# A change to a kernel

A Trainium2 kernel in raw Bass for eight cores. Each change is traced through the code before it is run; then its result is given, and at the end why.

## The inputs

From the reference program:

~~~python
kernel_name = 'mk_sandwich_d1_jaxref_1024_7ab660'
~~~

The reference program's inputs, by name, type and shape, before any split over the cores:

~~~text
L0_attn_x: float32 [8, 2048, 1024]
L0_attn_Wq: float32 [1024, 1024]
L0_attn_bq: float32 [1024]
L0_attn_Wk: float32 [1024, 1024]
L0_attn_bk: float32 [1024]
L0_attn_Wv: float32 [1024, 1024]
L0_attn_bv: float32 [1024]
L0_attn_Wo: float32 [1024, 1024]
L0_attn_bo: float32 [1024]
L0_ffn_ln1_g: float32 [1024]
L0_ffn_ln1_b: float32 [1024]
L0_ffn_ln2_g: float32 [1024]
L0_ffn_ln2_b: float32 [1024]
L0_ffn_Wq: float32 [1024, 1024]
L0_ffn_bq: float32 [1024]
L0_ffn_Wk: float32 [1024, 1024]
L0_ffn_bk: float32 [1024]
L0_ffn_Wv: float32 [1024, 1024]
L0_ffn_bv: float32 [1024]
L0_ffn_Wp: float32 [1024, 1024]
L0_ffn_bp: float32 [1024]
L0_ffn_gate_W: float32 [1024, 8]
L0_ffn_gate_b: float32 [8]
L0_ffn_exp_W1: float32 [8, 1024, 4096]
L0_ffn_exp_b1: float32 [8, 4096]
L0_ffn_exp_W2: float32 [8, 4096, 1024]
L0_ffn_exp_b2: float32 [8, 1024]
~~~

## The kernel

This version passes the check below. Parts that the changes do not touch are left out, as marked.

~~~python
import numpy as np
import ml_dtypes
from contextlib import ExitStack
import concourse.bass as bass
import concourse.mybir as mybir
from concourse.alu_op_type import AluOpType as OP
import concourse.bass_utils as bass_utils
F32 = mybir.dt.float32
BF16 = mybir.dt.bfloat16
I32 = mybir.dt.int32
AF = mybir.ActivationFunctionType
AX = mybir.AxisListType
D = 1024
T = 2048
NT = 16
NKC = 8
NPAIR = 8
NE = 8
LN_EPS = 1e-5
# ... lines 20 to 26 stand in the diff
    if _s < 3:
        GROUPS += [("T", 0, _s + 1, 0, 4)]
GROUPS += [("B", 0, 0, 0, 2), ("O", 0, 0, 0, 8), ("O", 0, 1, 0, 8), ("T", 1, 0, 0, 4), ("O", 0, 2, 0, 8), ("T", 1, 1, 0, 4)]
HEAD1 = [("K", 1, 0, 0, 4), ("O", 0, 3, 0, 2), ("K", 1, 0, 4, 4), ("O", 0, 3, 1, 2), ("V", 1, 0, 0, 4),
         ("O", 0, 3, 2, 2), ("O", 0, 3, 3, 2), ("V", 1, 0, 4, 4), ("Q", 1, 0, 0, 8)]
# ... lines 32 to 40 left out
DONE = {}
# ... lines 42 to 44 left out
    DONE[_k, _a, _s] = _n
    DONE[_k, _a, _s, _i] = _n
N_GROUP = _n
BESIDE = {(0, 0): [("K", 0, 1), ("V", 0, 1), ("Q", 0, 1), ("T", 0, 2)],
# ... lines 49 to 54 left out
          (1, 3): [("O", 1, 1), ("T", 2, 0), ("L", 2, 0), ("O", 1, 2), ("T", 2, 1), ("L", 2, 1)]}
TAIL = [("O", 1, 3), ("T", 2, 2), ("L", 2, 2), ("T", 2, 3), ("L", 2, 3)]
COUNT = {"K": 8, "V": 8, "Q": 8, "O": 8, "T": 4, "B": 2, "L": 1}
STEPS = {"K": 8, "V": 8, "Q": 8, "O": 8, "T": 2, "B": 8, "L": 4}
H_SLOT = [[0, 1, 3, 4], [4, 2, 0, 1], [1, 1, 1, 1]]
Q_SLOT = [[2, 0, 1, 3], [3, 4, 2, 0]]
def share(a, qs, k):
    total = sum(COUNT[g[0]] * STEPS[g[0]] for g in BESIDE[a, qs])
# ... lines 63 to 69 stand in the diff
FAR = 1.0e6
def build_nc():
    nc = bass.Bass("TRN2", target_bir_lowering=False)
    def din(name, shape, dt=F32):
        return nc.dram_tensor(name, shape, dt, kind="ExternalInput").ap()
    x_h = din("xcore", [T, D])
    aW = {w: din("L0_attn_W" + w, [D, D]) for w in "qkvo"}
    fW = {w: din("L0_ffn_W" + w, [D, D]) for w in "qkvp"}
# ... lines 78 to 82 left out
    w1_h = din("cc_W1", [NE * 8 * 128 * 2, 2048])
    w2_h = din("cc_W2", [NE * 8 * 128 * 2, 2048])
# ... lines 85 to 87 left out
    tok_h = din("cc_tok", [128, NT], I32)
    meta0_h = din("cc_meta", [128, 2 * NTL], I32)
    upper_h = din("cc_upper", [128, 128], BF16)
    identb_h = din("cc_identb", [128, 128], BF16)
    mask_h = din("cc_mask", [128, 128], BF16)
    out_h = nc.dram_tensor("out", [T, D], F32, kind="ExternalOutput").ap()
    x1s_h = nc.dram_tensor("x1s", [T, D], F32, kind="Internal").ap()
# ... lines 95 to 102 stand in the diff
    with ExitStack() as ctx:
        def sbt(name, shape, dt):
            return ctx.enter_context(nc.sbuf_tensor(name, shape, dt))
        def psb(name, shape, dt):
            return ctx.enter_context(nc.psum_tensor(name, shape, dt))
        def sem(name):
            return ctx.enter_context(nc.semaphore(name))
# ... lines 110 to 123 left out
        WS = [None, None, None]
        for i in (0, 2, 1):
            WS[i] = sba("WS%d" % i, [128, 8192], BF16)
        SL = [sba("SL%d" % i, [128, 4096], BF16) for i in range(5)]
# ... lines 128 to 130 left out
        RB = sba("RB", [128, 512], F32)
        BOB = sba("BOB", [128, 1024], F32)
        X = [sba("X%d" % i, [128, 1024], F32) for i in range(2)]
        Y = [sba("Y%d" % i, [128, 1024], F32) for i in range(2)]
        att_ctx.close()
        exp_ctx = ExitStack()
        def sbx(name, shape, dt):
            return exp_ctx.enter_context(nc.sbuf_tensor(name, shape, dt))
        UPP = sbx("UPP", [128, 128], BF16)
        ONES = sbx("ONES", [128, 128], BF16)
        RC = sbx("RC", [128, 256], F32)
        TOK = sbx("TOK", [128, NT], I32)
        B1A = sbx("B1A", [128, 256], F32)
        OH = sbx("OH", [128, 256], F32)
        RW = sbx("RW", [128, 512], F32)
# ... lines 146 to 152 stand in the diff
        META = sbx("META", [128, 2 * NTL], I32)
        W1C = [sbx("W1C%d" % i, [128, 4096], BF16) for i in range(8)]
        W2C = [sbx("W2C%d" % i, [128, 4096], BF16) for i in range(8)]
        MID = sbx("MID", [128, 32 * 256], BF16)
        XG = [sbx("XG%d" % i, [128, 1024], BF16) for i in range(4)]
        XT = [sbx("XT%d" % i, [128, 2048], BF16) for i in range(2)]
        YS = [sbx("YS%d" % i, [128, 1024], F32) for i in range(2)]
        B2B = sbx("B2B", [128, 1024], F32)
        B1T = sbx("B1T", [128, 256], F32)
        B1V = [sbx("B1V%d" % i, [128, 32], F32) for i in range(2)]
        FX = [sbx("FX%d" % i, [128, 1024], F32) for i in range(2)]
        FU = [sbx("FU%d" % i, [128, 1024], F32) for i in range(2)]
        exp_ctx.close()
        sc = [psb("sc%d" % i, [128, 1024], F32) for i in range(2)]
        cV = psb("cV", [128, 512], F32)
# ... lines 168 to 173 stand in the diff
        bk = [PPB[:, 8:16], PPB[:, 24:32]]
        ln_g = [PPB[:, 32:40], PPB[:, 48:56]]
# ... lines 176 to 184 left out
        bvw = Y[1][:].bitcast(BF16)[:, 0:1024]
        iota8 = RC[:, 0:8]
        thr = RC[:, 8:16]
        vnum = RC[:, 16:16 + NV]
# ... lines 189 to 195 stand in the diff
        d_gw = sem("d_gw")
        d_x = [sem("d_x%d" % i) for i in range(4)]
        d_ws = [sem("d_ws%d" % i) for i in range(3)]
        d_wl = [sem("d_wl%d" % i) for i in range(3)]
        d_cw = [sem("d_cw%d" % i) for i in range(5)]
        d_bob = sem("d_bob")
        d_x1s = [sem("d_x1s0"), sem("d_x1s1")]
        d_route = sem("d_route")
        d_meta0 = sem("d_meta0")
# ... lines 205 to 210 stand in the diff
        d_xg = [sem("d_xg0"), sem("d_xg1")]
        d_w1 = [sem("d_w1_%d" % i) for i in range(8)]
        d_w2 = [sem("d_w2_%d" % i) for i in range(8)]
# ... lines 214 to 218 left out
        v_set = sem("v_set")
        v_own = sem("v_own")
# ... lines 221 to 223 left out
        v_c = sem("v_c")
# ... lines 225 to 236 left out
        t_f = sem("t_f")
        t_s = sem("t_s")
        t_c = sem("t_c")
        t_rank = sem("t_rank")
        t_xt = sem("t_xt")
        t_h = sem("t_h")
# ... lines 243 to 248 stand in the diff
        wsrc = lambda w: w.rearrange("(kc p) d -> p kc d", p=128)
        wslot = lambda i: WS[i][:].rearrange("p (kc d) -> p kc d", d=1024)
        W_K, W_V, W_Q, W_O = [0, 1], [1, 2], [2, 0], [0, 1]
# ... lines 252 to 270 stand in the diff
                q.wait_ge(v_z, 13 + sl)
# ... lines 272 to 290 stand in the diff
                    q.wait_ge(v_z, 17 + tt)
                    q.wait_ge(d_x1s[sl], 16 * (tt // 2 + 1))
                    q.dma_start(out=X[sl][:], in_=x_r[tt + 2]).then_inc(d_x[sl], 16)
            q.wait_ge(v_f, DONE["O", 0, 3])
            q.dma_start(out=BOB[:], in_=fbp_h.partition_broadcast(128)).then_inc(d_bob, 16)
            for sl in range(2):
                q.wait_ge(v_z, 31 + sl)
                q.wait_ge(d_x1s[sl], 16 * 8)
# ... lines 299 to 305 stand in the diff
                    q.wait_ge(t_c, 2 * N_UNIT)
                    q.dma_start(out=UPP[:], in_=upper_h).then_inc(d_route, 16)
# ... lines 308 to 319 stand in the diff
            q.dma_start(out=META[:], in_=meta_h.rearrange("(p t) c -> p (t c)", p=128)).then_inc(d_meta, 16)
            for tt in range(NT):
                sl = tt % 2
                if tt >= 2:
                    q.wait_ge(v_out, tt - 1)
                    q.wait_ge(d_out[sl], 16 * (tt // 2))
                q.dma_start(out=FX[sl][:], in_=x1s_r[tt]).then_inc(d_fx[sl], 16)
                if tt == 0:
                    q.wait_ge(d_add, 16 * NTL)
                q.dma_start(out=FU[sl][:], in_=u_h[tt * 128:(tt + 1) * 128, :]).then_inc(d_fu[sl], 16)
# ... lines 330 to 336 left out
        def pool(g):
            g.dma_start(out=wslot(0), in_=wsrc(aW["k"])).then_inc(d_ws[0], 16)
            g.dma_start(out=wslot(1), in_=wsrc(aW["v"])).then_inc(d_ws[1], 16)
            g.dma_start(out=wslot(2), in_=wsrc(aW["q"])).then_inc(d_ws[2], 16)
            g.dma_start(out=GWSB[:, 0:64].rearrange("p (kc j) -> p kc j", j=8),
                        in_=gw_h.rearrange("(kc p) j -> p kc j", p=128)).then_inc(d_gw, 16)
            for i, w in enumerate((aW["o"], fW["k"], fW["v"], fW["q"], fW["p"])):
                if i >= 1:
# ... lines 345 to 359 stand in the diff
                if v == 0:
                    for h in range(2):
# ... lines 362 to 377 stand in the diff
                        g.dma_start(out=W2C[c][:, h * 2048:(h + 1) * 2048],
# ... lines 379 to 388 stand in the diff
                g.indirect_dma_start(out=B2B[:], out_offset=None, in_=eb2_h,
                                     in_offset=bass.IndirectOffsetOnAxis(ap=BIX[:, v:v + 1], axis=0),
                                     bounds_check=last_expert, oob_is_err=False).then_inc(d_b2, 16)
            def gather_x(v):
                if v >= 2:
                    g.wait_ge(t_xt, 2 * (v - 1))
                for i in range(2):
                    t = 2 * v + i
                    g.indirect_dma_start(out=XG[(v % 2) * 2 + i][:], out_offset=None, in_=h2_h,
                                         in_offset=bass.IndirectOffsetOnAxis(ap=META[:, 2 * t:2 * t + 1], axis=0),
                                         bounds_check=last_token, oob_is_err=False).then_inc(d_xg[v % 2], 16)
            def add_out(v):
                for i in range(2):
# ... lines 402 to 405 left out
                    g.indirect_dma_start(out=u_h, out_offset=bass.IndirectOffsetOnAxis(ap=META[:, 2 * t:2 * t + 1], axis=0),
                                         in_=YS[i][:], in_offset=None, compute_op=OP.add).then_inc(d_add, 16)
            g.wait_ge(t_c, 2 * N_UNIT)
            g.wait_ge(t_f, DONE["Q", 1, 3])
# ... lines 410 to 413 left out
            for tt in range(NT):
                for k in range(2):
                    n = tt * 2 + k
                    g.indirect_dma_start(out=meta_h, out_offset=bass.IndirectOffsetOnAxis(ap=SLI[:, 64 + n:65 + n], axis=0),
# ... lines 418 to 431 stand in the diff
            for c in range(8):
                load_w2(0, c)
# ... lines 434 to 439 stand in the diff
                    add_out(v - 1)
                if v + 1 < NV:
# ... lines 442 to 446 left out
            add_out(NV - 1)
        def pe(t):
# ... lines 449 to 454 left out
            def closed(i):
                count[0] += 1
                i.then_inc(t_f, 1)
            def project(kind, a, s, first, n):
                hs, qsl = SL[H_SLOT[a][s]], SL[Q_SLOT[a][s]]
                if kind == "K":
                    t.wait_ge(d_ws[0] if a == 0 else d_wl[1], 16)
                    t.wait_ge(v_f, DONE["T", a, s])
                if kind == "V":
                    t.wait_ge(d_ws[1] if a == 0 else d_wl[2], 16)
                if kind == "Q":
                    t.wait_ge(d_ws[2] if a == 0 else d_wl[0], 16 if a == 0 else 32)
                if kind == "O":
                    t.wait_ge(d_wl[a], 16 * (a + 1))
                    t.wait_ge(v_c, a * 32 + (s + 1) * 8)
# ... lines 470 to 502 left out
            def bias_row(a):
                t.wait_ge(d_wl[a], 16 * (a + 1))
# ... lines 505 to 514 left out
            def logits(s):
                t.wait_ge(d_gw, 16)
                t.wait_ge(v_f, DONE["T", 2, s])
# ... lines 518 to 534 left out
            def scores(a, qs, p, kt):
# ... lines 536 to 539 left out
                if p == 0 and kt == 0:
                    t.wait_ge(v_f, DONE["Q", a, qs])
# ... lines 542 to 554 left out
            def context(a, qs, p, kt):
                nkt = 4 * qs + 4
                u = a * N_UNIT + UNIT0[qs] + p * nkt + kt
                pair = a * 32 + qs * 8 + p
                j = max(0, kt - 4 * qs)
                t.wait_ge(s_exp, u + 1)
                if kt == 0 and pair >= 1:
                    t.wait_ge(v_c, pair)
# ... lines 563 to 568 left out
                i.then_inc(t_c, 1)
            t.wait_ge(d_const, 64)
            t.wait_ge(v_set, 2)
# ... lines 572 to 574 left out
            for a in range(2):
# ... lines 576 to 579 left out
                late = []
                for qs in range(4):
                    nkt = 4 * qs + 4
# ... lines 583 to 609 left out
            def transpose_x(v):
                t.wait_ge(d_xg[v % 2], 32 * (v // 2 + 1))
                for k in range(2):
# ... lines 613 to 616 left out
                    for j in range(4):
                        kc = 4 * k + j
                        for m in range(2):
                            i = t.transpose(out=banksb[k][:, j * 256 + m * 128:j * 256 + m * 128 + 128],
                                            in_=XG[(v % 2) * 2 + m][:, kc * 128:(kc + 1) * 128], identity=identb)
                    i.then_inc(t_xt, 1)
            transpose_x(0)
            for v in range(NV):
# ... lines 625 to 631 stand in the diff
                        t.wait_ge(s_gelu, v * 32 + hc - 3)
                    elif hc >= 2 and v >= 1:
                        t.wait_ge(s_gelu, (v - 1) * 32 + 29 + hc)
                    for kc in range(NKC):
                        i = t.matmul(out=banks[hc % 4][:, 0:256], lhsT=W1C[c][:, kc * 512 + (hc % 4) * 128:kc * 512 + (hc % 4) * 128 + 128],
                                     rhs=XT[v % 2][:, kc * 256:(kc + 1) * 256], start=(kc == 0), stop=(kc == NKC - 1))
                    i.then_inc(t_h, 1)
                if v + 1 < NV:
                    transpose_x(v + 1)
                if v >= 1:
                    t.wait_ge(v_y, 4 * v)
                else:
                    t.wait_ge(v_lg, 1)
# ... lines 645 to 651 stand in the diff
                            i = t.matmul(out=banks[4 + m * 2 + ds], lhsT=MID[:, hc * 256 + m * 128:hc * 256 + m * 128 + 128],
                                         rhs=W2C[c][:, (hc % 4) * 1024 + ds * 512:(hc % 4) * 1024 + ds * 512 + 512],
                                         start=(hc == 0), stop=(hc == 31))
# ... lines 655 to 657 left out
        def dve(v):
            own = [0]
            count = [0]
            here = [-1]
            tiles = [0, 0, 0]
            def mine(i):
                own[0] += 1
                return i.then_inc(v_own, 1)
            def stats(src, half):
                if half == 0:
                    v.wait_ge(v_own, own[0])
                mine(v.bn_stats(out=bnsc[:, half * 6:half * 6 + 6], in_=src[:, half * 512:(half + 1) * 512]))
            def deviation(second=None):
                n = len(asked)
                v.wait_ge(v_own, own[0])
# ... lines 673 to 676 left out
                else:
                    mine(v.bn_aggr(out=mv[n % 2], in_=bnsc))
                    v.wait_ge(v_own, own[0])
                    mine(v.tensor_scalar(out=vw[:, 0:1], in0=mv[n % 2][:, 1:2], scalar1=LN_EPS, scalar2=None, op0=OP.add))
                    mine(v.tensor_copy(out=XM[:, second:second + 1], in_=mv[n % 2][:, 0:1]))
                    v.tensor_scalar(out=vw[:, 1:2], in0=mv[n % 2][:, 1:2], scalar1=1.0 + LN_EPS, scalar2=LN_EPS * LN_EPS,
                                    op0=OP.mult, op1=OP.add).then_inc(v_var, 1)
# ... lines 684 to 690 left out
            def normal(src, m, rr):
                n = tiles[0]
                slab = n // 4
                if slab >= 2 and n % 4 == 0:
                    a, s = (slab - 2) // 4, (slab - 2) % 4
                    v.wait_ge(t_f, DONE["T", a, s])
                    if slab >= 10:
                        v.wait_ge(d_h2, 16 * 4 * (slab - 9))
                v.wait_ge(v_own, own[0])
                v.tensor_scalar(out=Z[slab % 2][:, (n % 4) * 1024:(n % 4 + 1) * 1024], in0=src, scalar1=m, scalar2=rr,
                                op0=OP.subtract, op1=OP.mult).then_inc(v_z, 1)
                tiles[0] += 1
            def rows():
                for tt in range(NT):
                    x = XR[tt % 4]
                    v.wait_ge(d_x[tt % 4], 16 * (tt // 4 + 1))
# ... lines 707 to 716 left out
                for tt in range(NT):
# ... lines 718 to 730 left out
                    v.wait_ge(d_x[tt % 2], 16 * (4 + tt // 2 + 1))
                    v.wait_ge(v_own, own[0])
                    v.tensor_tensor(out=x[:], in0=y[:], in1=x[:], op=OP.add).then_inc(v_x1, 1)
# ... lines 734 to 746 left out
                    v.wait_ge(v_z, tiles[0])
                    mine(v.scalar_tensor_tensor(out=XM[:, tt:tt + 1], in0=XM[:, tt:tt + 1], scalar=-1.0,
# ... lines 749 to 756 stand in the diff
                    tiles[2] += 1
                    yield
# ... lines 759 to 790 left out
            def evict(kind, a, s, first, n):
# ... lines 792 to 794 left out
                if kind == "B":
                    mine(v.tensor_copy(out=bvw.rearrange("p (c j) -> p c j", j=128),
                                       in_=bv[a].unsqueeze(2).broadcast_to([128, 8, 128])))
                    v.wait_ge(v_own, own[0])
                    v.tensor_copy(out=spare, in_=bv[a][:, 0:1]).then_inc(v_bv, 1)
                for c in range(first, first + n):
# ... lines 801 to 814 left out
                    v.wait_ge(t_f, g + 1)
# ... lines 816 to 826 left out
                    if kind == "T" and a >= 1:
                        for kk in range(2):
                            kc = 2 * c + kk
# ... lines 830 to 840 left out
                    if kind == "L":
                        i = v.tensor_tensor(out=LG[:, s * 32:(s + 1) * 32].rearrange("p (t e) -> p t e", e=8),
                                            in0=f[:, 0:32].rearrange("p (t e) -> p t e", e=8),
                                            in1=GB[:].unsqueeze(1).broadcast_to([128, 4, 8]), op=OP.add)
                    i.then_inc(v_f, 1)
                    count[0] += 1
                    if kind == "O" and c % 2 == 1:
                        tiles[1] += 1
                    yield
            def work(kind, a, s, first=0, n=None):
# ... lines 851 to 862 stand in the diff
            for k in range(5):
                for n, _ in enumerate(work(*GROUPS[k][:3])):
                    if k in (1, 2, 3) and n % 4 == 3:
                        advance(1)
            for a in range(2):
                if a == 1:
                    for kind, aa, s, first, n in HEAD1:
                        for k, _ in enumerate(work(kind, aa, s, first * (2 if kind == "O" else 1), n)):
                            if k % 3 == 2:
                                advance(1)
                late = []
                for qs in range(4):
                    nkt = 4 * qs + 4
                    beside = (step for w in BESIDE[a, qs] for step in work(*w))
                    done = 0
                    for p in range(NPAIR):
                        for kt in range(nkt):
# ... lines 880 to 883 left out
                            while late and late[0][0] <= UNIT0[qs] + k:
                                divide(a, *late.pop(0)[1:])
                            while done < share(a, qs, k):
                                next(beside)
                                done += 1
                            advance(3 if qs == 0 else 2 if qs == 3 and k % 3 == 0 else 1)
                    for _ in beside:
                        pass
                for _, qs, p in late:
                    divide(a, qs, p)
            for w in TAIL:
                for k, _ in enumerate(work(*w)):
                    if w[0] == "O" and k % 2 == 1:
                        advance(1)
            def cube(x):
                return x.rearrange("p (t e) -> p t e", e=8)
            lg, oh1, oh2 = cube(LG[:]), cube(OH[:, 0:128]), cube(OH[:, 128:256])
            wk = cube(RW[:, 0:128])
            wk2 = cube(RW[:, 128:256])
            m1, m2, km = RW[:, 256:272], RW[:, 272:288], RW[:, 288:304]
# ... lines 904 to 907 left out
            v.wait_ge(t_c, 2 * N_UNIT)
            v.wait_ge(d_route, 64)
            mine(v.memset(ONES[:], 1.0))
            def choose(logits, top, hot):
                mine(v.reduce_max(out=top, in_=logits, axis=AX.X))
                v.wait_ge(v_own, own[0])
                mine(v.tensor_tensor(out=wk, in0=logits, in1=over(top), op=OP.is_equal))
                v.wait_ge(v_own, own[0])
                mine(v.scalar_tensor_tensor(out=wk, in0=wk, scalar=-16.0, in1=each(iota8), op0=OP.mult, op1=OP.add))
                v.wait_ge(v_own, own[0])
                mine(v.tensor_reduce(out=km, in_=wk, axis=AX.X, op=OP.min))
                v.wait_ge(v_own, own[0])
                mine(v.tensor_tensor(out=hot, in0=wk, in1=over(km), op=OP.is_equal))
                v.wait_ge(v_own, own[0])
            choose(lg, m1, oh1)
            mine(v.scalar_tensor_tensor(out=wk2, in0=oh1, scalar=-1.0e30, in1=lg, op0=OP.mult, op1=OP.add))
            v.wait_ge(v_own, own[0])
            choose(wk2, m2, oh2)
            mine(v.tensor_tensor(out=cube(MB[:]), in0=oh1, in1=oh2, op=OP.add))
            v.wait_ge(v_own, own[0])
# ... lines 928 to 935 left out
            v.wait_ge(v_own, own[0])
            mine(v.tensor_tensor(out=sq, in0=cnt.unsqueeze(2).broadcast_to([128, 8, 8]),
                                 in1=thr.unsqueeze(1).broadcast_to([128, 8, 8]), op=OP.is_gt))
            v.wait_ge(v_own, own[0])
            mine(v.reduce_sum(out=nb, in_=sq, axis=AX.X))
            v.wait_ge(v_own, own[0])
            for mat, dst in ((linc, bend), (lstr, bst)):
                mine(v.tensor_tensor(out=sq, in0=mat.rearrange("p (a b) -> p a b", b=8),
                                     in1=nb.unsqueeze(1).broadcast_to([128, 8, 8]), op=OP.mult))
                v.wait_ge(v_own, own[0])
                mine(v.reduce_sum(out=dst, in_=sq, axis=AX.X))
                v.wait_ge(v_own, own[0])
            s1, s2 = RW[:, 464:480], RW[:, 480:496]
            mine(v.tensor_tensor(out=wk2, in0=cube(banks[0][:, 0:128]), in1=each(bst), op=OP.add))
            v.wait_ge(v_own, own[0])
            for hot, dst in ((oh1, s1), (oh2, s2)):
                mine(v.tensor_tensor(out=wk, in0=wk2, in1=hot, op=OP.mult))
                v.wait_ge(v_own, own[0])
                mine(v.reduce_sum(out=dst, in_=wk, axis=AX.X))
                v.wait_ge(v_own, own[0])
# ... lines 956 to 958 left out
            v.wait_ge(v_own, own[0])
            mine(v.tensor_scalar(out=SLI[:, 32:64], in0=SLI[:, 0:32], scalar1=127, scalar2=None, op0=OP.bitwise_and))
            mine(v.tensor_scalar(out=SLI[:, 64:96], in0=SLI[:, 0:32], scalar1=7, scalar2=None, op0=OP.logical_shift_right))
            v.wait_ge(v_own, own[0])
            mine(v.scalar_tensor_tensor(out=SLI[:, 64:96], in0=SLI[:, 32:64], scalar=float(NTL), in1=SLI[:, 64:96],
                                        op0=OP.mult, op1=OP.add))
            v.wait_ge(s_gate, 1)
            mine(v.tensor_tensor(out=w2, in0=gex, in1=w1, op=OP.mult))
            mine(v.tensor_copy(out=MSRCF.rearrange("p (t k c) -> p t k c", k=2, c=2)[:, :, 0, 1], in_=w1))
# ... lines 968 to 974 stand in the diff
            mine(v.reduce_sum(out=ev, in_=vo, axis=AX.X))
            mine(v.memset(same, 0.0))
            v.wait_ge(v_own, own[0])
# ... lines 978 to 995 stand in the diff
                v.wait_ge(d_ust[sl], 16 * 8)
            v.wait_ge(d_h2, 16 * NT)
            v.wait_ge(v_ix, 1)
            def first_bias(n):
# ... lines 1000 to 1004 left out
                v.wait_ge(v_own, own[0])
                if n >= 2:
                    v.wait_ge(s_gelu, (n - 1) * 32)
                v.reduce_sum(out=B1V[n % 2][:], in_=b1t, axis=AX.X).then_inc(v_b1, 1)
            def tokens(n):
                for k in range(2):
# ... lines 1011 to 1013 left out
                    for j in range(4):
                        kc = 4 * k + j
# ... lines 1016 to 1021 left out
            for n in range(NV):
# ... lines 1023 to 1026 left out
                for m in range(2):
# ... lines 1028 to 1030 left out
                    for ds in range(2):
                        v.wait_ge(t_y, n * 8 + 8)
                        v.tensor_tensor(out=YS[m][:, ds * 512:(ds + 1) * 512], in0=banks[4 + m * 2 + ds],
                                        in1=B2B[:, ds * 512:(ds + 1) * 512], op=OP.add).then_inc(v_y, 1)
                    v.wait_ge(v_y, 2 * tl + 2)
                    v.tensor_scalar(out=YS[m][:], in0=YS[m][:], scalar1=METAF[:, 2 * tl + 1:2 * tl + 2], scalar2=None,
                                    op0=OP.mult).then_inc(v_ys, 1)
            here[0] = 2 * N_UNIT
            for tt in range(NT):
                sl = tt % 2
                v.wait_ge(d_fu[sl], 16 * (tt // 2 + 1))
# ... lines 1042 to 1046 left out
                v.wait_ge(d_fx[sl], 16 * (tt // 2 + 1))
                v.wait_ge(v_own, own[0])
                v.tensor_tensor(out=FX[sl][:], in0=FX[sl][:], in1=FU[sl][:], op=OP.add).then_inc(v_out, 1)
        def act(s):
            own = [0]
            def mine(i):
                own[0] += 1
                return i.then_inc(s_own, 1)
            answers = [0]
            def answer(u):
                while answers[0] < len(asked):
                    n = answers[0]
                    ask, use, tile = asked[n]
                    if u < min(ask + 2, use):
                        return
                    s.wait_ge(v_var, n + 1)
                    if n >= 1:
                        s.wait_ge(s_rd, n)
                    if tile is None:
                        mine(s.activation(out=lnv[:, 0:1], in_=mv[n % 2][:, 1:2], func=AF.Ln, bias=EPS))
                        s.wait_ge(s_own, own[0])
                        s.activation(out=rd[n % 2], in_=lnv[:, 0:1], func=AF.Exp, scale=-0.5).then_inc(s_rd, 1)
                    else:
                        mine(s.activation(out=lnv, in_=vw, func=AF.Ln))
# ... lines 1071 to 1079 stand in the diff
                        for kt in range(nkt):
                            u = a * N_UNIT + UNIT0[qs] + p * nkt + kt
                            j = max(0, kt - 4 * qs)
                            s.wait_ge(t_s, u + 1)
                            if u >= RING:
                                s.wait_ge(t_c, u - RING + 1)
# ... lines 1086 to 1092 stand in the diff
            mine(s.activation(out=RW[:, 496:512], in_=RW[:, 320:336], func=AF.Ln, bias=1.0))
            s.wait_ge(s_own, own[0])
            s.activation(out=RW[:, 336:352], in_=RW[:, 496:512], func=AF.Exp, scale=-1.0).then_inc(s_gate, 1)
            for n in range(NV):
# ... lines 1097 to 1106 left out
        def _(eng):
            pe(eng)
        @block.vector
        def _(eng):
            dve(eng)
        @block.scalar
        def _(eng):
            act(eng)
        @block.gpsimd
        def _(eng):
            pool(eng)
        @block.sync
        def _(eng):
# ... lines 1120 to 1122 left out
def kernel(**inputs):
# ... lines 1124 to 1137 left out
    w1 = f32("L0_ffn_exp_W1").reshape(NE, 8, 128, 8, 512).transpose(0, 3, 2, 1, 4)
    shared["cc_W1"] = np.ascontiguousarray(w1).reshape(NE * 8 * 256, 2048)
    w2 = f32("L0_ffn_exp_W2").reshape(NE, 8, 4, 128, 1024).transpose(0, 1, 3, 2, 4)
    shared["cc_W2"] = np.ascontiguousarray(w2).reshape(NE * 8 * 256, 2048)
    shared["cc_b1"] = np.ascontiguousarray(f32("L0_ffn_exp_b1").reshape(NE, 32, 128).transpose(2, 1, 0)).reshape(128, 256)
    rc = np.zeros((128, 256), np.float32)
    rc[:, 0:8] = np.arange(8)
# ... lines 1145 to 1154 stand in the diff
    meta[:, :, 0] = TRASH + np.arange(128)[:, None]
    shared["cc_meta"] = meta.reshape(128, 2 * NTL)
    shared["cc_upper"] = np.triu(np.ones((128, 128), np.float32), 1).astype(ml_dtypes.bfloat16)
# ... lines 1158 to 1169 left out
~~~

## The check

Each version is built for the chip and then run in the instruction-level simulator with its race detector on. The run must end, and the outputs must be finite and agree with the reference within bounds. A version can fail by a data race, a semaphore race, a deadlock, NaN or inf, wrong values, a read of memory that it has not written, or a refusal by the build. The simulator fills memory that was never written with NaN and refuses most reads of bytes that still belong to an earlier tile. The race detector takes semaphore waits and drains, with what follows from them, as order. Queue order serves between TensorE's matmuls and transposes, except in the row-tile case below; on another engine it does not order a compute instruction's write after an earlier compute instruction's read, whatever the distance. It also counts as data races, when nothing orders them, two engines on one PSUM bank and 32-partition quadrant, reads included; two matmuls from different row tiles of one tiling mode into one bank and quadrant; and two Pool instructions in which different Q7 cores both read or both write the same 16 partitions, the cores being counted from each operand's start partition. A wait on an engine's compute instruction covers its earlier compute instructions. Most reads of SBUF or PSUM bytes last written under another tensor's name are refused, padding included.

## Change 1, to the kernel above

~~~diff
--- before.py
+++ after.py
@@ -20,7 +20,8 @@
 NEG = -1.0e9
 UNIT0 = [0, 32, 96, 192]
 N_UNIT = 320
-RING = 6
+FIRST = 44
+RING = 7
 GROUPS = [("T", 0, 0, 0, 4), ("K", 0, 0, 0, 8), ("V", 0, 0, 0, 8), ("Q", 0, 0, 0, 8), ("T", 0, 1, 0, 4)]
 for _s in (1, 2, 3):
     GROUPS += [("K", 0, _s, 0, 8), ("V", 0, _s, 0, 8), ("Q", 0, _s, 0, 8)]
@@ -63,7 +64,7 @@
     units = 8 * (4 * qs + 4) - 4
     return min(total, total * (k + 1) // units)
 def context_step(i):
-    return max(i + 2, 4 + i // 2)
+    return max(i + 2, 5 + i // 2)
 NV = 23
 NTL = 2 * NV
 TRASH = T
@@ -95,8 +96,8 @@
     u_h = nc.dram_tensor("u_rows", [T + 128, D], F32, kind="Internal").ap()
     h2_h = nc.dram_tensor("h2_rows", [T + 128, D], BF16, kind="Internal").ap()
     meta_h = nc.dram_tensor("slot_meta", [128 * NTL, 2], I32, kind="Internal").ap()
-    w1b_h = nc.dram_tensor("w1b", [NE * 4 * 128, 4096], BF16, kind="Internal").ap()
-    wb_h = [nc.dram_tensor("wb%d" % i, [D, D], BF16, kind="Internal").ap() for i in range(5)]
+    web_h = nc.dram_tensor("web", [(NE - 1) * 16 * 128, 4096], BF16, kind="Internal").ap()
+    wb_h = [nc.dram_tensor("wb%d" % i, [128, NKC * D], BF16, kind="Internal").ap() for i in range(5)]
     x_r = x_h.rearrange("(t p) d -> t p d", p=128)
     out_r = out_h.rearrange("(t p) d -> t p d", p=128)
     x1s_r = x1s_h.rearrange("(t p) d -> t p d", p=128)
@@ -146,7 +147,6 @@
         MB = sbx("MB", [128, 128], BF16)
         SLI = sbx("SLI", [128, 96], I32)
         WIX = sbx("WIX", [128, NV * 16], I32)
-        WJX = sbx("WJX", [128, NV * 4], I32)
         BIX = sbx("BIX", [128, NV], I32)
         VOH = sbx("VOH", [128, NV * 8], F32)
         MSRC = sbx("MSRC", [128, NT * 4], I32)
@@ -168,6 +168,8 @@
         cS = psb("cS", [128, 512], F32)
         fb = [psb("fb%d" % i, [128, 512], F32) for i in range(2)]
         banks = [sc[0][:, 0:512], sc[0][:, 512:1024], sc[1][:, 0:512], sc[1][:, 512:1024], cV[:], cS[:], fb[0][:], fb[1][:]]
+        XL = [X[tt % 2][:] if tt < 12 else SL[3 + (tt - 12) // 2][:].bitcast(F32)[:, (tt % 2) * 1024:(tt % 2) * 1024 + 1024]
+              for tt in range(NT)]
         banksb = [b.bitcast(BF16) for b in banks]
         fbb = [f[:].bitcast(BF16) for f in fb]
         bq = [PPB[:, 0:8], PPB[:, 16:24]]
@@ -189,7 +191,6 @@
         crow = RC[:, 48:64]
         linc = RC[:, 64:128]
         lstr = RC[:, 128:192]
-        hrow = RC[:, 192:196]
         METAF = META[:].bitcast(F32)
         MSRCF = MSRC[:].bitcast(F32)
         d_const = sem("d_const")
@@ -205,6 +206,7 @@
         d_zero = sem("d_zero")
         d_cv = [sem("d_cv0"), sem("d_cv1")]
         d_ust = [sem("d_ust0"), sem("d_ust1")]
+        d_xl = [sem("d_xl%d" % i) for i in range(4)]
         d_h2 = sem("d_h2")
         d_ms = sem("d_ms")
         d_meta = sem("d_meta")
@@ -243,6 +245,7 @@
         t_y = sem("t_y")
         s_own = sem("s_own")
         s_rd = sem("s_rd")
+        s_rs = sem("s_rs")
         s_exp = sem("s_exp")
         s_gate = sem("s_gate")
         s_gelu = sem("s_gelu")
@@ -252,19 +255,18 @@
         XR = [X[0], X[1], Y[0], Y[1]]
         def sp(q):
             q.dma_start(out=identb, in_=identb_h).then_inc(d_const, 16)
-            for tt in range(3):
+            for tt in range(4):
                 q.dma_start(out=XR[tt][:], in_=x_r[tt]).then_inc(d_x[tt], 16)
-            q.wait_ge(v_set, 1)
-            q.dma_start(out=u_h[TRASH:TRASH + 128, :], in_=Y[1][:]).then_inc(d_zero, 16)
-            q.dma_start(out=h2_h[TRASH:TRASH + 128, :], in_=Y[1][:].bitcast(BF16)[:, 0:1024]).then_inc(d_zero, 16)
-            q.wait_ge(d_zero, 32)
-            q.dma_start(out=XR[3][:], in_=x_r[3]).then_inc(d_x[3], 16)
             q.dma_start(out=PPB[:], in_=pp_h).then_inc(d_const, 16)
             q.dma_start(out=MASK[:], in_=mask_h).then_inc(d_const, 16)
             q.dma_start(out=GB[:], in_=gb_h.partition_broadcast(128)).then_inc(d_const, 16)
             for tt in range(4, NT):
                 q.wait_ge(v_z, tt - 3)
                 q.dma_start(out=XR[tt % 4][:], in_=x_r[tt]).then_inc(d_x[tt % 4], 16)
+            q.wait_ge(v_set, 1)
+            for k in range(2):
+                q.dma_start(out=u_h[TRASH:TRASH + 128, k * 512:(k + 1) * 512], in_=RB[:]).then_inc(d_zero, 16)
+            q.dma_start(out=h2_h[TRASH:TRASH + 128, :], in_=RB[:].bitcast(BF16)).then_inc(d_zero, 16)
             q.dma_start(out=BOB[:], in_=abo_h.partition_broadcast(128)).then_inc(d_bob, 16)
             q.dma_start(out=meta_h.rearrange("(p t) c -> p (t c)", p=128), in_=meta0_h).then_inc(d_meta0, 16)
             for sl in range(2):
@@ -272,19 +274,19 @@
                 q.dma_start(out=X[sl][:], in_=x_r[sl]).then_inc(d_x[sl], 16)
             q.wait_ge(d_cw[0], 16)
             q.wait_ge(t_f, DONE["K", 0, 3])
-            q.dma_start(out=wslot(0), in_=wsrc(wb_h[0])).then_inc(d_wl[0], 16)
+            q.dma_start(out=WS[0][:], in_=wb_h[0]).then_inc(d_wl[0], 16)
             q.wait_ge(d_cw[1], 16)
             q.wait_ge(t_f, DONE["V", 0, 3])
-            q.dma_start(out=wslot(1), in_=wsrc(wb_h[1])).then_inc(d_wl[1], 16)
+            q.dma_start(out=WS[1][:], in_=wb_h[1]).then_inc(d_wl[1], 16)
             q.wait_ge(d_cw[2], 16)
             q.wait_ge(t_f, DONE["Q", 0, 3])
-            q.dma_start(out=wslot(2), in_=wsrc(wb_h[2])).then_inc(d_wl[2], 16)
+            q.dma_start(out=WS[2][:], in_=wb_h[2]).then_inc(d_wl[2], 16)
             for tt in range(NT):
                 sl = tt % 2
                 if tt == 12:
                     q.wait_ge(d_cw[3], 16)
                     q.wait_ge(t_f, DONE["O", 0, 3, 3])
-                    q.dma_start(out=wslot(0), in_=wsrc(wb_h[3])).then_inc(d_wl[0], 16)
+                    q.dma_start(out=WS[0][:], in_=wb_h[3]).then_inc(d_wl[0], 16)
                 q.wait_ge(v_x1, tt + 1)
                 q.dma_start(out=x1s_r[tt], in_=X[sl][:]).then_inc(d_x1s[sl], 16)
                 if tt + 2 < NT:
@@ -299,7 +301,7 @@
                 q.dma_start(out=X[sl][:], in_=x1s_r[sl]).then_inc(d_x[sl], 16)
             q.wait_ge(d_cw[4], 16)
             q.wait_ge(t_f, DONE["K", 1, 3])
-            q.dma_start(out=wslot(1), in_=wsrc(wb_h[4])).then_inc(d_wl[1], 16)
+            q.dma_start(out=WS[1][:], in_=wb_h[4]).then_inc(d_wl[1], 16)
             for tt in range(NT):
                 sl = tt % 2
                 if tt == 13:
@@ -308,12 +310,16 @@
                     q.dma_start(out=RC[:], in_=rc_h).then_inc(d_route, 16)
                     q.dma_start(out=TOK[:], in_=tok_h).then_inc(d_route, 16)
                     q.dma_start(out=B1A[:], in_=eb1_h).then_inc(d_route, 16)
+                if tt == 2:
+                    for k in range(4):
+                        q.wait_ge(t_f, DONE["O", 1, k // 2])
+                        q.dma_start(out=XL[12 + k], in_=x1s_r[12 + k]).then_inc(d_xl[k], 16)
                 q.wait_ge(v_u, tt + 1)
-                q.dma_start(out=u_h[tt * 128:(tt + 1) * 128, :], in_=X[sl][:]).then_inc(d_ust[sl], 16)
+                q.dma_start(out=u_h[tt * 128:(tt + 1) * 128, :], in_=XL[tt]).then_inc(d_ust[sl], 16)
                 q.wait_ge(v_z, 33 + tt)
                 q.dma_start(out=h2_h[tt * 128:(tt + 1) * 128, :],
                             in_=Z[(tt // 4) % 2][:, (tt % 4) * 1024:(tt % 4 + 1) * 1024]).then_inc(d_h2, 16)
-                if tt + 2 < NT:
+                if tt + 2 < 12:
                     q.wait_ge(d_ust[sl], 16 * (tt // 2 + 1))
                     q.dma_start(out=X[sl][:], in_=x1s_r[tt + 2]).then_inc(d_x[sl], 16)
             q.wait_ge(d_ms, 16 * 2 * NT)
@@ -345,15 +351,17 @@
                     g.wait_ge(d_cw[i - 1], 16)
                 else:
                     g.wait_ge(d_ws[2], 16)
-                g.dma_start(out=wb_h[i], in_=w).then_inc(d_cw[i], 16)
-            for n in range(16):
-                if n >= 2:
-                    g.wait_ge(d_cv[n % 2], 16 * (n // 2))
-                r0 = (n // 2) * 2048 + 1024 + (n % 2) * 512
-                g.dma_start(out=w1b_h[n * 256:(n + 1) * 256, :].rearrange("r (h x) -> (r h) x", x=2048),
-                            in_=w1_h[r0:r0 + 512, :]).then_inc(d_cv[n % 2], 16)
-            last_row = g.to_reg(NE * 2048 - 1)
-            last_half = g.to_reg(NE * 512 - 1)
+                g.dma_start(out=wb_h[i].rearrange("p (kc d) -> p kc d", d=1024), in_=wsrc(w)).then_inc(d_cw[i], 16)
+            def convert(n0, n1):
+                for n in range(n0, n1):
+                    if n >= 2:
+                        g.wait_ge(d_cv[n % 2], 16 * (n // 2))
+                    src = w1_h if n % 8 < 4 else w2_h
+                    r0 = (1 + n // 8) * 2048 + (n % 4) * 512
+                    g.dma_start(out=web_h[n * 256:(n + 1) * 256, :].rearrange("r (h x) -> (r h) x", x=2048),
+                                in_=src[r0:r0 + 512, :]).then_inc(d_cv[n % 2], 16)
+            convert(0, FIRST)
+            last_row = g.to_reg((NE - 1) * 2048 - 1)
             last_expert = g.to_reg(NE - 1)
             last_token = g.to_reg(T + 127)
             def load_w1(v, c):
@@ -362,16 +370,13 @@
                         g.dma_start(out=W1C[c][:, h * 2048:(h + 1) * 2048],
                                     in_=w1_h[c * 256:(c + 1) * 256, :].rearrange("(p h) x -> h p x", h=2)[h]).then_inc(d_w1[c], 16)
                     return
+                if c == 0 and v <= 7:
+                    for k in range(2):
+                        g.wait_ge(d_cv[k], 16 * 4 * v)
                 g.wait_ge(t_h, (v - 1) * 32 + 4 * c + 4)
-                if c >= 4:
-                    g.indirect_dma_start(out=W1C[c][:], out_offset=None, in_=w1b_h,
-                                         in_offset=bass.IndirectOffsetOnAxis(ap=WJX[:, v * 4 + c - 4:v * 4 + c - 3], axis=0),
-                                         bounds_check=last_half, oob_is_err=False).then_inc(d_w1[c], 16)
-                    return
-                for h in range(2):
-                    g.indirect_dma_start(out=W1C[c][:, h * 2048:(h + 1) * 2048], out_offset=None, in_=w1_h,
-                                         in_offset=bass.IndirectOffsetOnAxis(ap=WIX[:, v * 16 + 2 * c + h:v * 16 + 2 * c + h + 1], axis=0),
-                                         bounds_check=last_row, oob_is_err=False).then_inc(d_w1[c], 16)
+                g.indirect_dma_start(out=W1C[c][:], out_offset=None, in_=web_h,
+                                     in_offset=bass.IndirectOffsetOnAxis(ap=WIX[:, v * 16 + c:v * 16 + c + 1], axis=0),
+                                     bounds_check=last_row, oob_is_err=False).then_inc(d_w1[c], 16)
             def load_w2(v, c):
                 if v == 0:
                     for h in range(2):
@@ -379,10 +384,9 @@
                                     in_=w2_h[c * 256:(c + 1) * 256, :].rearrange("(p h) x -> h p x", h=2)[h]).then_inc(d_w2[c], 16)
                     return
                 g.wait_ge(t_y, (v - 1) * 8 + c + 1)
-                for h in range(2):
-                    g.indirect_dma_start(out=W2C[c][:, h * 2048:(h + 1) * 2048], out_offset=None, in_=w2_h,
-                                         in_offset=bass.IndirectOffsetOnAxis(ap=WIX[:, v * 16 + 2 * c + h:v * 16 + 2 * c + h + 1], axis=0),
-                                         bounds_check=last_row, oob_is_err=False).then_inc(d_w2[c], 16)
+                g.indirect_dma_start(out=W2C[c][:], out_offset=None, in_=web_h,
+                                     in_offset=bass.IndirectOffsetOnAxis(ap=WIX[:, v * 16 + 8 + c:v * 16 + 9 + c], axis=0),
+                                     bounds_check=last_row, oob_is_err=False).then_inc(d_w2[c], 16)
             def load_b2(v):
                 if v >= 1:
                     g.wait_ge(v_y, 4 * v)
@@ -418,14 +422,12 @@
                                          in_=MSRC[:, 2 * n:2 * n + 2], in_offset=None).then_inc(d_ms, 16)
             g.wait_ge(v_ix, 1)
             g.wait_ge(d_meta, 16)
-            g.wait_ge(d_cv[0], 16 * 8)
-            g.wait_ge(d_cv[1], 16 * 8)
             g.wait_ge(t_f, N_GROUP)
             g.wait_ge(v_f, N_GROUP)
             for sl in range(2):
                 g.wait_ge(d_ust[sl], 16 * 8)
             g.wait_ge(d_h2, 16 * NT)
-            g.wait_ge(d_zero, 32)
+            g.wait_ge(d_zero, 48)
             gather_x(0)
             gather_x(1)
             load_b2(0)
@@ -434,6 +436,7 @@
             for v in range(NV):
                 if v + 2 < NV:
                     gather_x(v + 2)
+                convert(min(56, FIRST + 2 * v), min(56, FIRST + 2 * v + 2))
                 if v + 1 < NV:
                     load_w1(v + 1, 0)
                 if v >= 1:
@@ -625,7 +628,7 @@
                 for hc in range(32):
                     c = hc // 4
                     if hc % 4 == 0:
-                        t.wait_ge(d_w1[c], 32 * (v + 1) if c < 4 else 16 * (v + 2))
+                        t.wait_ge(d_w1[c], 16 * (v + 2))
                     if hc == 0:
                         t.wait_ge(v_xt, 2 * v + 2)
                     if hc >= 4:
@@ -645,7 +648,7 @@
                 for hc in range(32):
                     c = hc // 4
                     if hc % 4 == 0:
-                        t.wait_ge(d_w2[c], 32 * (v + 1))
+                        t.wait_ge(d_w2[c], 16 * (v + 2))
                     t.wait_ge(s_gelu, v * 32 + hc + 1)
                     for m in range(2):
                         for ds in range(2):
@@ -749,8 +752,11 @@
                                                 in1=XR2[:, 2 * tt:2 * tt + 1], op0=OP.mult, op1=OP.mult))
                     yield
                 for tt in range(NT):
-                    x, y = X[tt % 2], Y[tt % 2]
-                    v.wait_ge(d_x[tt % 2], 16 * (12 + tt // 2 + 1))
+                    x, y = XL[tt], Y[tt % 2]
+                    if tt < 12:
+                        v.wait_ge(d_x[tt % 2], 16 * (12 + tt // 2 + 1))
+                    else:
+                        v.wait_ge(d_xl[tt - 12], 16)
                     v.wait_ge(v_f, count[0])
                     v.scalar_tensor_tensor(out=x[:], in0=x[:], scalar=XR2[:, 2 * tt:2 * tt + 1], in1=y[:],
                                            op0=OP.mult, op1=OP.add).then_inc(v_u, 1)
@@ -851,12 +857,9 @@
                 return evict(kind, a, s, first, COUNT[kind] if n is None else n)
             def divide(a, qs, p):
                 pair = a * 32 + qs * 8 + p
-                ctx_out = SL[Q_SLOT[a][qs]][:, p * 512:(p + 1) * 512]
-                v.wait_ge(t_c, a * N_UNIT + UNIT0[qs] + (p + 1) * (4 * qs + 4))
-                mine(v.reciprocal(out=RB[:], in_=cS[:]))
-                v.wait_ge(v_own, own[0])
-                v.tensor_tensor(out=ctx_out, in0=cV[:], in1=RB[:], op=OP.mult).then_inc(v_c, 1)
-            v.memset(Y[1][:], 0.0).then_inc(v_set, 1)
+                v.wait_ge(s_rs, pair + 1)
+                v.tensor_tensor(out=SL[Q_SLOT[a][qs]][:, p * 512:(p + 1) * 512], in0=cV[:], in1=RB[:], op=OP.mult).then_inc(v_c, 1)
+            v.memset(RB[:], 0.0).then_inc(v_set, 1)
             v.memset(ONE[:], 1.0).then_inc(v_set, 1)
             v.memset(EPS, LN_EPS).then_inc(v_set, 1)
             v.wait_ge(d_const, 64)
@@ -968,7 +971,7 @@
             v.wait_ge(v_own, own[0] - 1)
             v.tensor_copy(out=MSRCF.rearrange("p (t k c) -> p t k c", k=2, c=2)[:, :, 1, 1], in_=w2).then_inc(v_meta, 1)
             vo = VOH[:].rearrange("p (v e) -> p v e", e=8)
-            ev, same, row, rhalf = RW[:, 0:NV], RW[:, 32:32 + NV], RW[:, 64:64 + NV], RW[:, 96:96 + NV]
+            ev, same, row = RW[:, 0:NV], RW[:, 32:32 + NV], RW[:, 64:64 + NV]
             mine(v.tensor_tensor(out=vo, in0=vnum.unsqueeze(2).broadcast_to([128, NV, 8]),
                                  in1=bend.unsqueeze(1).broadcast_to([128, NV, 8]), op=OP.is_ge))
             v.wait_ge(v_own, own[0])
@@ -978,18 +981,13 @@
             mine(v.tensor_scalar(out=ev, in0=ev, scalar1=7.0, scalar2=None, op0=OP.min))
             v.wait_ge(v_own, own[0])
             mine(v.tensor_tensor(out=same[:, 1:NV], in0=ev[:, 1:NV], in1=ev[:, 0:NV - 1], op=OP.is_equal))
-            mine(v.tensor_scalar(out=row, in0=ev, scalar1=2048.0, scalar2=None, op0=OP.mult))
-            v.wait_ge(v_own, own[0])
-            mine(v.tensor_scalar(out=rhalf, in0=ev, scalar1=512.0, scalar2=None, op0=OP.mult))
+            mine(v.tensor_scalar(out=row, in0=ev, scalar1=2048.0, scalar2=-2048.0, op0=OP.mult, op1=OP.add))
+            v.wait_ge(v_own, own[0])
             mine(v.scalar_tensor_tensor(out=row, in0=same, scalar=FAR, in1=row, op0=OP.mult, op1=OP.add))
-            v.wait_ge(v_own, own[0] - 1)
-            mine(v.scalar_tensor_tensor(out=rhalf, in0=same, scalar=FAR, in1=rhalf, op0=OP.mult, op1=OP.add))
             mine(v.scalar_tensor_tensor(out=BIX[:], in0=same, scalar=FAR, in1=ev, op0=OP.mult, op1=OP.add))
             v.wait_ge(v_own, own[0])
             mine(v.tensor_tensor(out=vo, in0=ev.unsqueeze(2).broadcast_to([128, NV, 8]),
                                  in1=iota8.unsqueeze(1).broadcast_to([128, NV, 8]), op=OP.is_equal))
-            mine(v.tensor_tensor(out=WJX[:].rearrange("p (v c) -> p v c", c=4), in0=rhalf.unsqueeze(2).broadcast_to([128, NV, 4]),
-                                 in1=hrow.unsqueeze(1).broadcast_to([128, NV, 4]), op=OP.add))
             v.tensor_tensor(out=WIX[:].rearrange("p (v c) -> p v c", c=16), in0=row.unsqueeze(2).broadcast_to([128, NV, 16]),
                             in1=crow.unsqueeze(1).broadcast_to([128, NV, 16]), op=OP.add).then_inc(v_ix, 1)
             for sl in range(2):
@@ -1071,9 +1069,20 @@
                         s.wait_ge(s_own, own[0])
                         s.activation(out=XR2[:, 2 * tile:2 * tile + 2], in_=lnv, func=AF.Exp, scale=-0.5).then_inc(s_rd, 1)
                     answers[0] += 1
+            def invert(a, qs, p):
+                pair = a * 32 + qs * 8 + p
+                s.wait_ge(t_c, a * N_UNIT + UNIT0[qs] + (p + 1) * (4 * qs + 4))
+                if pair >= 1:
+                    s.wait_ge(v_c, pair)
+                else:
+                    s.wait_ge(d_zero, 48)
+                mine(s.activation(out=RB[:], in_=cS[:], func=AF.Ln))
+                s.wait_ge(s_own, own[0])
+                s.activation(out=RB[:], in_=RB[:], func=AF.Exp, scale=-1.0).then_inc(s_rs, 1)
             s.wait_ge(v_set, 3)
             answer(-1)
             for a in range(2):
+                late = []
                 for qs in range(4):
                     nkt = 4 * qs + 4
                     for p in range(NPAIR):
@@ -1086,7 +1095,13 @@
                             s.activation(out=PR[u % RING][:].rearrange("p (h c) -> p h c", h=2)[:, :, j * 128:512],
                                          in_=sc[u % 2][:].rearrange("p (h c) -> p h c", h=2)[:, :, j * 128:512],
                                          func=AF.Exp).then_inc(s_exp, 1)
+                            if kt == nkt - 1:
+                                late.append((UNIT0[qs] + p * nkt + context_step(kt), qs, p))
+                            while late and late[0][0] <= UNIT0[qs] + p * nkt + kt:
+                                invert(a, *late.pop(0)[1:])
                             answer(u)
+                for _, qs, p in late:
+                    invert(a, qs, p)
             s.wait_ge(v_lg, 1)
             mine(s.activation(out=RW[:, 320:336], in_=RW[:, 304:320], func=AF.Exp))
             s.wait_ge(s_own, own[0])
@@ -1145,10 +1160,9 @@
     rc[:, 8:16] = 256 * np.arange(8)
     rc[:, 8] = -1
     rc[:, 16:16 + NV] = np.arange(NV)
-    rc[:, 48:64] = 2 * np.arange(128)[:, None] + 256 * (np.arange(16)[None, :] // 2) + np.arange(16)[None, :] % 2
+    rc[:, 48:64] = np.arange(128)[:, None] + 128 * np.arange(16)[None, :]
     rc[:, 64:128] = np.tri(8).reshape(64)
     rc[:, 128:192] = 256 * np.tri(8, k=-1).reshape(64)
-    rc[:, 192:196] = np.arange(128)[:, None] + 128 * np.arange(4)[None, :]
     shared["cc_route"] = rc
     shared["cc_tok"] = (np.arange(128)[:, None] + 128 * np.arange(NT)[None, :]).astype(np.int32)
     meta = np.zeros((128, NTL, 2), np.int32)
~~~

### Trace

**Step 1. The hunks in order.**
- `RING` 6 to 7 (PR slots), new `FIRST`; `context_step` floor 4 to 5.
- DRAM: `w1b` goes, `web` [7·2048, 4096] comes; `wb%d` becomes [128, 8192].
- `WJX`, `hrow` go. `XL` added: X[0]/X[1] for tiles 0–11, halves of SL[3]/SL[4] for tiles 12–15. New `d_xl[4]`, `s_rs`.
- SP start: Y[1] no longer zeroed; RB feeds three zero stores (`d_zero` 48). Whole-slot weight loads.
- SP last row loop: at `tt == 2` four XL loads behind `t_f`; stores from `XL[tt]`; X reloads stop at tile 11.
- Pool: `wb` conversion by partition, `convert`, single-index gathers of 4096 columns, `d_zero` 48.
- PE: `d_w1`/`d_w2` thresholds `16 * (v + 2)`.
- DVE: XL in the third row pass; `divide` without the reciprocal; RB memset; WIX arithmetic.
- ACT: `invert` (Ln then Exp(-x) of cS into RB).
- Host: `crow` values.

**Step 2. Ring and context_step.** Contexts at nkt = 4 now fall on steps 5, 5, 6, 6; at nkt = 16 unit 15 stays at 17. Could exp u wait for a context not yet issued? It needs `t_c >= u - 6`, so unit u-7 done, and the longest lag is 5 steps, so that context was issued by step u-2. Across slabs, pair 7 of qs 0 ends at 28 + 6 = 34 while qs 1 pair 0 first needs step 37. The order holds. The PR allocation stands in lines left out; one more [128,1024] bf16 slot would be 2 KiB, and no total can be formed.

**Step 3. Invert and divide.** Which accesses to RB and cS need order? ACT writes RB after `s.wait_ge(v_c, pair)`, that is after the previous divide has read it; for pair 0, `d_zero` 48 follows the DMA reads, and those follow `v_set` 1 from the memset. Between Ln and Exp stands `s.wait_ge(s_own, own[0])`. DVE reads after `s_rs >= pair + 1`. ACT reads bank cS and DVE reads bank cV, which are different banks. PE's next first context waits `v_c >= pair`, behind both reads. The PSUM page's bank-collision rule is met. ACT issues `invert` before `answer(u)` at the same step, so an answer never precedes the inversion that DVE may be held on.

**Step 4. Zero stores.** RB is 512 fp32: two column halves fill u_h's 1024 columns, and the bf16 view fills h2's 1024. Three stores give 48, matching Pool and ACT. Load 3, into Y[1], no longer waits for a memset of Y[1], and that memset is gone. Nothing is left over.

**Step 5. Weights.** One expert is 2048 rows of `web`, eight chunks of 256. W1 of an expert is 8·128 = 1024 rows, four chunks, as `n % 8 < 4` has it. WIX = 2048·(ev-1) + p + 128·c, with c 0–7 for W1 and 8–15 for W2. Waiting `16 * 4 * v` on each parity means 8v chunks. For v = 7 that is 448 = 16·28, and 56 chunks give 28 per parity. Before `load_w1(7, 0)`, at loop v = 6, `convert` has reached min(56, 58) = 56. Since `thr[0]` is -1 each expert has a block, so block v uses an expert of at most v. `d_w1`: 32 for v = 0, then 16 each, so 16(v+2). The `wb` layout written by `wsrc(w)` equals the slot layout read back.

**Step 6. XL memory.** SL[3] and SL[4] hold 8192 bytes per partition, so two fp32 tiles each. In layer 1 they are `Q_SLOT[1][0]` and `Q_SLOT[1][1]`, whose last readers are O,1,0 and O,1,1. `q.wait_ge(t_f, DONE["O", 1, k // 2])` names those, and H_SLOT[2] uses SL[1] only. As memory reuse this is ordered and keeps one tensor name.

**Step 7. What can SP's wait at tt == 2 be held by?** SP is one in-order stream, and a wait stops everything behind it. On entry X tiles 0 and 1 are loaded; iteration 0 loads tile 2, iteration 1 loads tile 3. Tile 4 is loaded only at the end of iteration 2, by `q.dma_start(out=X[sl][:], in_=x1s_r[tt + 2])`. The new block precedes it, and at k = 2 it waits for all of O,1,1.

O,s has `COUNT` 8 groups, two halves for each of four tiles (`HEAD1` pairs one tile with two groups, and `tiles[1]` steps at odd c). So O,1,1 covers tiles 4, 4, 5, 5, 6, 6, 7, 7. Its last group must be finished by PE for `t_f` to reach `DONE["O", 1, 1]`.

**Step 8. Can PE finish O,1,1 with tile 4 unloaded?** `fb` has two banks, so group 7 can be written only after group 5 (tile 6, second half) has been evicted. The eviction feeds `y = Y[tt % 2]`; tile 6 uses Y[0], which holds tile 4 until the instruction with `in1=y[:]` for tile 4 has read it. That instruction follows `v.wait_ge(d_x[tt % 2], 16 * (12 + tt // 2 + 1))`: 16·15 = 240 for tile 4. `d_x[0]` counts 4 first-pass loads, 8 second-pass loads, then tiles 0 and 2: 14·16 = 224. The fifteenth is the tile-4 load behind SP's wait.

The cycle is: SP waits for PE's group 7; PE needs DVE's eviction of tile 6; DVE waits for `d_x[0]` 240; SP issues that load later. The exact waits in `project` and `evict` are left out, but the two banks and two Y buffers require them for correct data, whatever their wording.

**Step 9. Is that reading contradicted by the older gate?** In the second pass, `tt == 12` waits `DONE["O", 0, 3, 3]`, tile 15. There tiles 12 and 13 are already loaded. Group 7 needs tile 14's eviction, which needs only tile 12's Y. So a gate at iteration tt tolerates output up to tile tt+3: 12 + 3 = 15 is allowed. At iteration 2 the bound is tile 5, and O,1,1 goes to tile 7. The same count passes the old gate and fails the new one.

**Step 10. Weighing.** The RB chain, web counts and XL reuse close. The SP gate forms a cycle on every schedule, since no other queue loads X tile 4. The forecast is that the run stops late in the second attention, with SP, PE, DVE and then the rest waiting for ever.

Verdict before the run: it deadlocks (chance of passing: 5 in 100).

### Result

The version deadlocked.

~~~text
DeadlockException: Deadlock detected!
simulate(): machine quiescent with 5 timeline(s) still parked — deadlock:
  Core 0: DVE waits for ACT, ACT waits for DVE.
  Core 0: DVE is stuck at I-20796 (EventSemaphore, just before kernel.py:861): s_rs (Sem187) is 31 and must be >= 32. ACT I-23951 (Activation, kernel.py:1081) would add 1, but comes 44 instructions after I-23907, where ACT is stuck; 32 more instructions would add to it.
  Core 0: ACT is stuck at I-23907 (EventSemaphore, just before kernel.py:1064): v_var (Sem162) is 40 and must be >= 41. DVE I-20819 (BNStatsAggregate, kernel.py:679) would add 1, but comes 23 instructions after I-20796, where DVE is stuck; 39 more instructions would add to it.
  Core 0: PE is stuck at I-4259 (EventSemaphore, just before kernel.py:477): v_f (Sem164) is 146 and must be >= 147. DVE I-20799 (TensorScalarPtr, kernel.py:823) would add 1, but comes 3 instructions after I-20796, where DVE is stuck; 165 more instructions would add to it.
  Core 0: PL is stuck at I-27017 (EventSemaphore, just before kernel.py:370): t_c (Sem180) is 320 and must be >= 640. PE I-4650 (Matmult, kernel.py:569) would add 1, but comes 391 instructions after I-4259, where PE is stuck; 319 more instructions would add to it.
  Core 0: SP is stuck at I-28276 (EventSemaphore, just before kernel.py:289): t_f (Sem178) is 148 and must be >= 166. PE I-4267 (Matmult, kernel.py:477) would add 1, but comes 8 instructions after I-4259, where PE is stuck; 163 more instructions would add to it.
~~~

## Trying a fix

DVE, in `divide` for pair 31, waits for `s_rs` 32; ACT, in `answer`, waits for `v_var` 41, which DVE adds 23 instructions later. Pair 31 matures at 304 + 17 = 321, past unit 319, so DVE divides it in its flush, before HEAD1's asks. The change placed ACT's flush after `answer(319)`, which likely already takes HEAD1's requests used at 319: eight answers of five instructions plus the fifth of `invert` give the 44. Step 3 missed this flush. The repair must invert pair 31 before those answers; its contexts need no later DVE step, since `share` ends at k = 123. Layer 1 gets the same order. SP's gate at `tt == 2`, which steps 7 and 8 found, is still ahead: tile 4's load must precede the wait for O,1,1.

~~~diff
--- before.py
+++ after.py
@@ -311,5 +311,5 @@
                     q.dma_start(out=TOK[:], in_=tok_h).then_inc(d_route, 16)
                     q.dma_start(out=B1A[:], in_=eb1_h).then_inc(d_route, 16)
-                if tt == 2:
+                if tt == 8:
                     for k in range(4):
                         q.wait_ge(t_f, DONE["O", 1, k // 2])
@@ -1098,9 +1098,7 @@
                             if kt == nkt - 1:
                                 late.append((UNIT0[qs] + p * nkt + context_step(kt), qs, p))
-                            while late and late[0][0] <= UNIT0[qs] + p * nkt + kt:
+                            while late and (late[0][0] <= UNIT0[qs] + p * nkt + kt or u == (a + 1) * N_UNIT - 1):
                                 invert(a, *late.pop(0)[1:])
                             answer(u)
-                for _, qs, p in late:
-                    invert(a, qs, p)
             s.wait_ge(v_lg, 1)
             mine(s.activation(out=RW[:, 320:336], in_=RW[:, 304:320], func=AF.Exp))
~~~

At units 319 and 639 the last inversion now precedes every answer, as DVE's division precedes the later requests. Its context wait rests on PE and on evictions that end by k = 123. At `tt == 8` tile 7 has been normalised, so O,1,1 is finished and SP's gate holds nothing. Risks are a dependency in left-out lines, expert tensors laid over the late X tiles, and logarithm accuracy; these were hidden by the deadlock. Chance of passing: 77 in 100.

The patched version passed the check.

The run bears out that both orders can finish together. It tests neither hunk alone, so the SP gate's cycle stays unproven, and it was not run on a chip. The ACT hunk cures the deadlock reported at the end of the first attention and gives the second the same order; no run showed a deadlock there. It also holds any earlier request due at units 319 or 639 behind the last contexts. `tt == 8` gives up early loading of tiles 12 and 13, which wait for O,1,0 alone. That HEAD1's requests are used at 319 rested on left-out lines.

## Why change 1 failed

The rule is that of two in-order engines: a result that a consumer awaits must not stand behind a wait which that consumer satisfies later in its own program. Before the change `divide` did its own `v.reciprocal` after `t_c`, so DVE waited there for PE's contexts alone, and their exps stand before the last answers on ACT. A chip would hang too: the code's own in-order waits form the cycle.

The trace in hindsight. The outcome was reached by a wrong cause. Step 3 decided it wrongly: "an answer never precedes the inversion that DVE may be held on" leaves out the last pair of each attention.

Step 10 is false in "The RB chain, web counts and XL reuse close" (the RB chain does not) and in "late in the second attention": `t_c` is 320, the end of the first.

Steps 7 to 9 argue for a second fault. The count of 240 against 224 recounts correctly. Step 9's bound is one tile short of what two banks and two Y buffers alone allow: by them the last group of tile n needs X tile n - 3, and tiles up to tt + 1 are loaded, so by these alone output can reach at most tt + 4, tile 6 at iteration 2. Tile 7 still exceeds it, but the failing run stopped before that gate. That cycle was never run, and step 8 rested partly on left-out lines. The patched version moves the gate to `tt == 8`, so its pass does not test the cycle either.

To carry over. When a result moves to another in-order engine, list that engine's instructions after the loop ends too: leftover work must not stand behind a wait that its consumer meets only later.
